# A change to a kernel

A Trainium2 kernel in raw Bass for eight cores. Each change is traced through the code before it is run; then its result is given, and at the end why.

## The inputs

From the reference program:

~~~python
kernel_name = 'mk_seq_preln_d1_jaxref_1024_e7882f'
def setup_inputs(seed: int = 0):
    np.random.seed(seed)
    _w = jnp.asarray
    def _L0_attn_setup():
        import jax, jax.numpy as jnp
        import numpy as np
        import math
        EMBED_DIM = 1024
        NUM_HEADS = 16
        NUM_KV_HEADS = 16
        DEPTH = 12
        HEAD_DIM = EMBED_DIM // NUM_HEADS // 2
        LAMBDA_INIT = 0.8 - 0.6 * math.exp(-0.3 * DEPTH)
        EPS = 1e-05
        THETA = 0.0001
        def rope(q):
            b, s, h, d = q.shape
            pos = jnp.arange(s, dtype=jnp.float32)[:, None]
            freq = 1.0 / THETA ** (2.0 * jnp.arange(d // 2, dtype=jnp.float32) / d)
            ang = pos * freq
            cos = jnp.cos(ang)[None, :, None, :].astype(q.dtype)
            sin = jnp.sin(ang)[None, :, None, :].astype(q.dtype)
            qr = q.reshape(b, s, h, d // 2, 2)
            q0, q1 = (qr[..., 0], qr[..., 1])
            out = jnp.stack([q0 * cos - q1 * sin, q0 * sin + q1 * cos], axis=-1)
            return out.reshape(q.shape)
        key = jax.random.key(seed)
        ks = jax.random.split(key, 10)
        d = EMBED_DIM
        sd = 1.0 / math.sqrt(d)
        return {'x': jax.random.normal(ks[0], (1, 2048, d), dtype=jnp.float32), 'Wq': jax.random.normal(ks[1], (d, d), dtype=jnp.float32) * sd, 'Wk': jax.random.normal(ks[2], (d, d), dtype=jnp.float32) * sd, 'Wv': jax.random.normal(ks[3], (d, d), dtype=jnp.float32) * sd, 'Wo': jax.random.normal(ks[4], (d, d), dtype=jnp.float32) * sd, 'lambda_q1': jax.random.normal(ks[5], (HEAD_DIM,), dtype=jnp.float32) * 0.1, 'lambda_k1': jax.random.normal(ks[6], (HEAD_DIM,), dtype=jnp.float32) * 0.1, 'lambda_q2': jax.random.normal(ks[7], (HEAD_DIM,), dtype=jnp.float32) * 0.1, 'lambda_k2': jax.random.normal(ks[8], (HEAD_DIM,), dtype=jnp.float32) * 0.1, 'subln_g': jnp.ones((2 * HEAD_DIM,), dtype=jnp.float32)}
    _L0_attn_in = _L0_attn_setup()
    def _L0_ffn_setup():
        import jax, jax.numpy as jnp
        import numpy as np
        B, S, D, E = (4, 4096, 1024, 8)
        key = jax.random.key(seed)
        ks = jax.random.split(key, 6)
        scale = 1.0 / np.sqrt(D)
        return {'tokens': jax.random.normal(ks[0], (B, S, D), dtype=jnp.float32), 'gate_w': jax.random.normal(ks[1], (D, E), dtype=jnp.float32) * scale, 'w0': jax.random.normal(ks[2], (D, D), dtype=jnp.float32) * scale, 'b0': jax.random.normal(ks[3], (D,), dtype=jnp.float32) * 0.01, 'w1': jax.random.normal(ks[4], (D, D), dtype=jnp.float32) * scale, 'b1': jax.random.normal(ks[5], (D,), dtype=jnp.float32) * 0.01}
    _L0_ffn_in = _L0_ffn_setup()
    _d = {
        "L0_attn_x": _L0_attn_in["x"],
        "L0_attn_Wq": _L0_attn_in["Wq"],
        "L0_attn_Wk": _L0_attn_in["Wk"],
        "L0_attn_Wv": _L0_attn_in["Wv"],
        "L0_attn_Wo": _L0_attn_in["Wo"],
        "L0_attn_lambda_q1": _L0_attn_in["lambda_q1"],
        "L0_attn_lambda_k1": _L0_attn_in["lambda_k1"],
        "L0_attn_lambda_q2": _L0_attn_in["lambda_q2"],
        "L0_attn_lambda_k2": _L0_attn_in["lambda_k2"],
        "L0_attn_subln_g": _L0_attn_in["subln_g"],
        "L0_ffn_gate_w": _L0_ffn_in["gate_w"],
        "L0_ffn_w0": _L0_ffn_in["w0"],
        "L0_ffn_b0": _L0_ffn_in["b0"],
        "L0_ffn_w1": _L0_ffn_in["w1"],
        "L0_ffn_b1": _L0_ffn_in["b1"],
    }
    _x0 = _d["L0_attn_x"]
    _d["L0_attn_x"] = jax.random.normal(jax.random.fold_in(jax.random.key(seed), 1), (4, 4096, 1024), dtype=_x0.dtype)
    del _x0
    return _d
~~~

## The kernel

This version passes the check below. Parts that the changes do not touch are left out, as marked.

~~~python
import numpy as np
import ml_dtypes
import concourse.bass as bass
import concourse.mybir as mybir
from concourse.bass_utils import run_bass_kernel_spmd
from contextlib import ExitStack
F32 = mybir.dt.float32
BF16 = mybir.dt.bfloat16
AF = mybir.ActivationFunctionType
ALU = mybir.AluOpType
AX = mybir.AxisListType
B, S, D = 4, 4096, 1024
QT = 2048
NT = 32
NCH = 8
LAMBDA_INIT = 0.8 - 0.6 * float(np.exp(-3.6))
EPS = 1e-5
SCALE = float(1.0 / np.sqrt(32.0))
NU = 32
US = 2 * NT
NTL = NU * US
RING = 8
SLOTS = (0, 6, 12, 22, 28, 34, 40, 46, 52, 58)
SS_STEP, NORM_STEP = 18, 20
class Count:
    def __init__(self):
        self.n = 0
    def up(self, by=1):
        self.n += by
        return self.n
def unit(u):
    if u < 16:
        return u // 2, u % 2
    return (u - 16, 2) if u < 24 else (u - 24, 3)
def key_seq(u, m):
    return (u // 2) * 2 + m if u < 16 else 2 * u - 16 + m
def key_end(ks):
    u = 2 * (ks // 2) + 1 if ks < 16 else 16 + (ks - 16) // 2
    return (2 * u + ks % 2 + 1) * NT
def value_seq(u):
    return u // 2 if u < 16 else u - 8
def value_end(vs):
    u = 2 * vs + 1 if vs < 8 else vs + 8
    return (2 * u + 2) * NT
def slot_of(ls):
    for k, at in enumerate(SLOTS):
        if at <= ls < at + 6:
            return k, ls - at
    return None, None
def side_of(u, k):
    if u < 12:
        q, s = u // 4 + 1, (u % 4) * 10 + k
        if s < 16:
            return ("k", q, s // 2, s % 2)
        if s < 24:
            return ("q", q, (s - 16) // 2, s % 2)
        return ("v", q, s - 24)
    for c, u0 in ((0, 16), (1, 20), (2, 25)):
        if u0 <= u < u0 + 4:
            return tail_of(c, (u - u0) * 10 + k)
    return None
def tail_of(c, s):
    if s < 8:
        return ("wo", c, s // 2, s % 2)
    if 9 <= s < 21:
        t, a = (s - 9) // 3, (s - 9) % 3
        return ("g", c, t) if a == 2 else ("t", c, t, a)
    if 21 <= s < 29:
        return ("e", c, 0, (s - 21) // 2, (s - 21) % 2)
    if 31 <= s < 39:
        return ("e", c, 1, (s - 31) // 2, (s - 31) % 2)
    return None
def tail_slot(u, k):
    for c, u0 in ((0, 16), (1, 20), (2, 25)):
        if u0 <= u < u0 + 4:
            return c, (u - u0) * 10 + k
    return None, None
def use_numbers():
    use, rot = {}, {}
    def add(label):
        use[label] = len(use)
        if label[0] in "kq" and label[-1] == 1:
            rot[label[:3]] = len(rot)
    for t in range(NT + 4):
        c, part = t // 4 - 1, t % 4
        if c < 0:
            continue
        if part == 0:
            add(("k", 0, c, 0))
            add(("k", 0, c, 1))
        elif part == 1 and c < 4:
            add(("q", 0, c, 0))
            add(("q", 0, c, 1))
        elif part >= 2:
            add(("v", 0, 2 * c + part - 2))
        if c == 4 and part == 1:
            add(("n", 0, 0))
            add(("n", 0, 2))
    add(("n", 0, 1))
    first = len(use)
    for u in range(NU + 1):
        for ls in range(US):
            k, ph = slot_of(ls)
            if ls == SS_STEP and u >= 1:
                add(("ss", u - 1))
            if ls == NORM_STEP and u < 12 and u % 4:
                add(("n", u // 4 + 1, u % 4 - 1))
            if u < NU and ph == 0 and side_of(u, k):
                add(side_of(u, k))
    last = len(use)
    for s in range(40):
        if tail_of(3, s):
            add(tail_of(3, s))
    return use, rot, first, last
USE, ROT, FIRST_MAIN, FIRST_END = use_numbers()
def stored_all(kind, q, b):
    return 32 * sum(1 for k, r in ROT.items() if k[:2] == (kind, q) and r % 2 == b)
def square_set(q, ev):
    if q == 0:
        return ((0, None), (0, ("n", 0, 0)), (1, None))[ev]
    return ((0, ("n", 0, 1) if q == 1 else ("n", q - 1, 2)),
            (1, ("n", 0, 2) if q == 1 else ("n", q - 1, 1)),
            (0, ("n", q, 0)))[ev]
def build_program():
    nc = bass.Bass("TRN2", target_bir_lowering=False)
    def din(name, shape, dt=F32):
        return nc.dram_tensor(name, shape, dt, kind="ExternalInput").ap()
    def dint(name, shape, dt=BF16):
        return nc.dram_tensor(name, shape, dt, kind="Internal").ap()
    x_d = din("x", [S, D])
    wk_d = din("wk", [D, D])
    wq_d = din("wq", [D, D])
    wv_d = din("wv", [D, D])
# ... lines 134 to 148 left out
    out_d = nc.dram_tensor("out", [QT, D], F32, kind="ExternalOutput").ap()
# ... lines 150 to 155 left out
    def sem(name):
        return st.enter_context(nc.semaphore(name))
    def sb(scope, name, shape, dt):
        return scope.enter_context(nc.sbuf_tensor(name, shape, dt))
    def ps(scope, name, shape, dt):
        return scope.enter_context(nc.psum_tensor(name, shape, dt))
# ... lines 162 to 164 left out
    s_wk = sem("s_wk")
    s_wq = sem("s_wq")
    s_wv = sem("s_wv")
# ... lines 168 to 175 left out
    s_pu = sem("s_pu")
# ... lines 177 to 204 left out
    s_ast = [[sem(f"s_ast{i}_{b}") for b in range(2)] for i in range(4)]
# ... lines 206 to 260 left out
    wk = sb(p1, "wk_s", [128, NCH * 256], BF16)
    wq = sb(p1, "wq_s", [128, NCH * 256], BF16)
    wv = sb(p1, "wv_s", [128, NCH * 256], BF16)
# ... lines 264 to 278 left out
    wo = sb(p2, "wo_s", [128, NCH * D], BF16)
# ... lines 280 to 308 left out
    PRO_BANKS = (psP, psX, psY, psZ, pr[0], pr[1])
    END_BANKS = (psP, pn[0], pn[1], pn[2], pn[3])
    def bank_of(label):
        k = USE[label]
        if k < FIRST_MAIN:
            return PRO_BANKS[k % 6]
        if k < FIRST_END:
            return psP
        return END_BANKS[(k - FIRST_END) % 5]
    def taken_before(label):
        k = USE[label]
        if k < FIRST_MAIN:
            return max(k - 5, 0)
        return k if k < FIRST_END else k - 4
    hT_v = hT.rearrange("p (c t) -> p c t", c=NCH)
    attn_v = attn_s.rearrange("(g p) t -> p g t", p=128)
    def sync_program(sp):
        for dst, src in ((identb, identb_d), (identf, identf_d), (onesblk, onesblk_d),
                         (ones32, ones32_d), (blk8, blk8_d), (gvec, gvec_d)):
            sp.dma_start(out=dst[:, :], in_=src[:, :]).then_inc(s_cst, 16)
        sp.dma_start(out=lamv[:, :], in_=lamv_d[0:1, :].partition_broadcast(128)).then_inc(s_cst, 16)
# ... lines 330 to 339 left out
        def load_keys(u, m):
            ks = key_seq(u, m)
            p = unit(u)[0]
            q, b = p // 2, ks % 3
            if ks == 0:
                sp.wait_ge(s_kz, 2)
            for i in range(2):
                if stored_all("k", q, i) > 0:
                    sp.wait_ge(s_kst[q][i], stored_all("k", q, i))
            if ks >= 3:
                sp.wait_ge(s_smm, key_end(ks - 3))
            for hd in range(2):
                m8 = 4 * (p % 2) + 2 * hd + m
                for e in range(2):
                    r = 64 * hd + 16 * e
                    sp.dma_start(out=Kb[b][r:r + 16, :], in_=K_s[q, e, m8 * 16:m8 * 16 + 16, :]
                                 ).then_inc(s_kld[b], 16)
        def load_values(u):
            vs, p = value_seq(u), unit(u)[0]
            for i in range(2):
                sp.wait_ge(s_vst[p // 2][i], 128)
            if vs >= 2:
                sp.wait_ge(s_satt, value_end(vs - 2))
            sp.dma_start(out=Vb[vs % 2][:, :], in_=V_s[p, :, :]).then_inc(s_vld[vs % 2], 16)
        def load_queries(u):
            p, qc = unit(u)
            q, b = p // 2, u % 3
            for i in range(2):
                if stored_all("q", q, i) > 0:
                    sp.wait_ge(s_qst[q][i], stored_all("q", q, i))
            sp.wait_ge(s_mst, 16 * (q + 1))
            if u >= 3:
                sp.wait_ge(s_smm, US * (u - 2))
            for m in range(2):
                for hd in range(2):
                    m8 = 4 * (p % 2) + 2 * hd + m
                    for e in range(2):
                        r = 64 * hd + 16 * e
                        sp.dma_start(out=Qb[b][m][r:r + 16, :],
                                     in_=Q_s[q, e, m8 * 16:m8 * 16 + 16, qc * 512:qc * 512 + 512]
                                     ).then_inc(s_qld[b], 16)
                    sp.dma_start(out=Qb[b][m][64 * hd + 32:64 * hd + 33, :],
                                 in_=M_s[q, m8:m8 + 1, :]).then_inc(s_qld[b], 16)
        def load_chunk(c):
            for b in range(2):
                if c >= 2 or b == c:
                    sp.wait_ge(s_ast[c][b], 128 if c < 2 else 64)
            if c == 0:
                sp.wait_ge(s_w2, 16)
            else:
                sp.wait_ge(s_pu, USE[("wo", c - 1, 3, 1)] + 1)
            sp.dma_start(out=attT.rearrange("p (g t) -> p g t", g=NCH)[:, :, :],
                         in_=attn_v[:, :, c * 512:(c + 1) * 512]).then_inc(s_atl, 16)
            for t in range(4):
                if c >= 1:
                    sp.wait_ge(s_y, 8 * (c - 1) + 4 + t + 1)
                r = c * 512 + t * 128
                sp.dma_start(out=x1[t][:, :], in_=x_d[r:r + 128, :]).then_inc(s_x1l[t], 16)
        for u in range(NU):
            new = u >= 16 or u % 2 == 0
            if new:
                load_keys(u, 0)
                load_values(u)
            load_queries(u)
            if new:
                load_keys(u, 1)
            if u in (16, 20, 25):
                load_chunk((u - 16) // 4)
        load_chunk(3)
        for t in range(4):
            sp.wait_ge(s_out[t], 64)
    def tensor_program(te):
        te.wait_ge(s_cst, 112)
        def open_use(label):
            if taken_before(label) > 0:
                te.wait_ge(s_pe, taken_before(label))
            return bank_of(label)
        def project(label, lo, hi):
            kind, q = label[0], label[1]
            bank = open_use(label) if lo == 0 else bank_of(label)
            if lo == 0:
                te.wait_ge({"k": s_wk, "q": s_wq, "v": s_wv}[kind], 16 * (q + 1))
            if kind == "v":
                for n in range(2 * lo, 2 * hi):
# ... lines 424 to 438 left out
        def norms(q, ev):
            bank = open_use(("n", q, ev))
            sq = (sqA, sqB)[square_set(q, ev)[0]]
            c0 = 4 if ev == 1 else 0
            te.wait_ge(s_sqv, ROT[("q", q, 3) if ev == 2 else ("k", q, c0 + 3)] + 1)
            for j in range(4):
                mm = te.matmul(bank[32 * j:32 * j + 32, :], blk8[:, :], sq[j][:, :],
                               start=True, stop=True, tile_position=(0, 32 * j),
                               skip_group_check=True)
            mm.then_inc(s_pu, 1)
# ... lines 449 to 508 left out
        def sum_tiles(k):
            n, j = k // NT, k % NT
            if j == 3 and n >= 1:
                te.wait_ge(s_zf, n)
            for q in range(4):
                p0 = (k - 3 + q) % RING * 1024
                for hd in range(2):
                    c0 = 64 * (q % 2) + 32 * hd
                    mm = te.matmul(psZ[c0:c0 + 32, :], ones32[:, :],
                                   pt[:, p0 + hd * 512:p0 + hd * 512 + 512],
                                   start=(j == 3 and q < 2), stop=(j == NT - 1 and q >= 2),
                                   tile_position=(0, c0), skip_group_check=True)
            mm.then_inc(s_zb, 1)
        def sum_squares(u):
            bank = open_use(("ss", u))
            te.wait_ge(s_csq, u + 1)
            te.matmul(bank[:, :], onesblk[:, :], xs[:, :], start=True, stop=True).then_inc(s_pu, 1)
# ... lines 526 to 558 left out
        def expert(label, lo, hi):
# ... lines 560 to 567 left out
            if hi == NCH:
                mm.then_inc(s_pu, 1)
        def side(label, lo, hi):
            kind = label[0]
            if kind in "kqv":
                project(label, lo, hi)
            elif kind == "wo":
                out_proj(label, lo, hi)
            elif kind == "t":
                turn_h2(label, lo, hi)
            elif kind == "g":
                gate(label, lo, hi)
            else:
                expert(label, lo, hi)
        for i in range(NTL + US):
# ... lines 583 to 589 left out
                    sum_tiles(k)
            if u >= 1 and ls == SS_STEP:
                sum_squares(u - 1)
            if u < 12 and u % 4 and ls == NORM_STEP:
                norms(u // 4 + 1, u % 4 - 1)
            slot, ph = slot_of(ls)
            if u < NU and slot is not None and ph < 4 and side_of(u, slot):
                side(side_of(u, slot), 2 * ph, 2 * ph + 2)
        te.wait_ge(s_se, NTL)
        for s in range(40):
            if tail_of(3, s):
                side(tail_of(3, s), 0, NCH)
    def vector_program(ve):
        dv = Count()
        def step(inst):
            inst.then_inc(s_dv, 1)
            ve.wait_ge(s_dv, dv.up())
# ... lines 607 to 626 left out
        def shift(t):
            a, o = t % 4, 2 * (t % 4)
            ve.wait_ge(s_rstd, t + 1)
            ve.tensor_scalar(rst[:, 8 + a:9 + a], mv[:, o:o + 1], rst[:, 4 + a:5 + a], -1.0,
                             op0=ALU.mult, op1=ALU.mult).then_inc(s_nmr, 1)
        def rotate(label):
            kind, q, c, e = label
            bank = bank_of(label)
            r = ROT[label[:3]]
            if q == 0:
                ve.wait_ge(s_tab[c // 2], 32)
            if r >= 1 and e == 0:
                ve.wait_ge(s_rt, r)
            ve.wait_ge(s_pu, USE[label] + 1)
            cs, sn = cosT[:, c * 512:c * 512 + 512], sinT[:, c * 512:c * 512 + 512]
            if e == 0:
                ve.tensor_tensor(tec[:, :], bank[:, :], cs, op=ALU.mult)
                ve.tensor_tensor(tes[:, :], bank[:, :], sn, op=ALU.mult).then_inc(s_pe, 1)
            else:
                ve.tensor_tensor(tos[:, :], bank[:, :], sn, op=ALU.mult)
                ve.tensor_tensor(toc[:, :], bank[:, :], cs, op=ALU.mult).then_inc(s_pe, 1)
# ... lines 648 to 655 left out
        def largest(q, ev):
            label = ("n", q, ev)
            ve.wait_ge(s_pu, USE[label] + 1)
            ve.reduce_max(red[:, :], bank_of(label)[:, :], axis=AX.X).then_inc(s_pe, 1)
            ve.wait_ge(s_pe, USE[label] + 1)
            for j in range(4):
                i = ve.tensor_copy(mx[:, 4 * ev + j:4 * ev + j + 1], red[32 * j:32 * j + 32, :])
            step(i)
        def shift_product():
            ve.reduce_max(mx[:, 12:13], mx[:, 0:8], axis=AX.X)
            step(ve.reduce_max(mx[:, 13:14], mx[:, 8:12], axis=AX.X))
            ve.tensor_tensor(mx[:, 14:15], mx[:, 12:13], mx[:, 13:14], op=ALU.mult).then_inc(s_mp, 1)
        def shift_row(q):
            ve.wait_ge(s_ms, q + 1)
            if q >= 1:
                ve.wait_ge(s_mst, 16 * q)
            ve.tensor_scalar(mrow[:, :], ones8[:, :], mx[0:8, 15:16], -1.0, op0=ALU.mult,
                             op1=ALU.mult).then_inc(s_mr, 1)
# ... lines 674 to 697 left out
        def take_group(n):
            ve.wait_ge(s_satt, (n + 1) * NT)
            step(ve.tensor_copy(xs[:, :], psX[:, :]))
            ve.tensor_tensor(asum[:, :], xs[:, :], psY[:, :], op=ALU.add).then_inc(s_xy, 1)
            ve.wait_ge(s_zb, (n + 1) * NT // 4)
            step(ve.tensor_copy(zc[:, :], psZ[:, :]))
            ve.tensor_tensor(zs[:, :], zc[0:64, :], psZ[64:128, :], op=ALU.add).then_inc(s_zf, 1)
            ve.wait_ge(s_zf, n + 1)
        def invert(part):
            i = ve.reciprocal(zc[0:64, part * 128:part * 128 + 128], zs[:, part * 128:part * 128 + 128])
            if part == 3:
                step(i)
        def spread():
            for part in range(4):
                h0 = 32 * (part // 2)
                i = ve.tensor_copy(zrep[32 * part:32 * part + 32, :], zc[h0:h0 + 32, :])
            step(i)
        def first_map(u):
            ve.wait_ge(s_xy, 2 * u + 1)
            step(ve.tensor_tensor(t1[u % 2][:, :], asum[:, :], zrep[:, :], op=ALU.mult))
# ... lines 718 to 724 left out
        def mean_square(u):
            ve.wait_ge(s_pu, USE[("ss", u)] + 1)
            ve.tensor_scalar(ubuf[:, :], bank_of(("ss", u))[:, :], 1.0 / 64, float(EPS),
                             op0=ALU.mult, op1=ALU.add).then_inc(s_cu, 1)
            ve.wait_ge(s_cu, u + 1)
            ve.nop().then_inc(s_pe, 1)
        def finish_unit(u):
            ve.wait_ge(s_cr, u + 1)
            if u >= 2:
                p, qc = unit(u - 2)
                ve.wait_ge(s_ast[qc][u % 2], 16 * (p + 1 if qc < 2 else p // 2 + 1))
            ve.scalar_tensor_tensor(anbuf[u % 2][:, :], t1[u % 2][:, :], gg[:, 0:1], ubuf[:, :],
                                    op0=ALU.mult, op1=ALU.mult).then_inc(s_can, 1)
        def add_residual(label):
            _, c, t, h = label
            ve.wait_ge(s_pu, USE[label] + 1)
            ve.wait_ge(s_x1l[t], 16 * (c + 1))
            ve.tensor_tensor(x1[t][:, h * 512:h * 512 + 512], bank_of(label)[:, :],
                             x1[t][:, h * 512:h * 512 + 512], op=ALU.add).then_inc(s_pe, 1)
        def keep_turned(label):
            _, c, t, a = label
            ve.wait_ge(s_pu, USE[label] + 1)
            if 4 * c + t >= 2:
                ve.wait_ge(s_h2t, 2 * (4 * c + t - 2) + a + 1)
            ve.tensor_copy(h2f[t % 2][:, a * 512:a * 512 + 512], bank_of(label)[:, :]
                           ).then_inc(s_pe, 1)
        def keep_logits(label):
            _, c, t = label
            ve.wait_ge(s_pu, USE[label] + 1)
            ve.tensor_copy(lg[:, 8 * t:8 * t + 8], bank_of(label)[:, 0:8]).then_inc(s_pe, 1)
        def keep_expert(label):
            _, c, e, t, h = label
            ve.wait_ge(s_pu, USE[label] + 1)
            if e == 0 and c >= 1 and h == 0:
                ve.wait_ge(s_out[t], 16 * c)
            if e == 1:
                ve.wait_ge(s_y, 8 * c + t + 1)
            ve.tensor_tensor(zb[t][:, h * 512:h * 512 + 512], bank_of(label)[:, :],
                             bbc[e][:, h * 512:h * 512 + 512], op=ALU.add).then_inc(s_pe, 1)
        def take(label):
            kind = label[0]
            if kind in "kq":
                rotate(label)
            elif kind == "v":
                keep_values(label)
            elif kind == "wo":
                add_residual(label)
            elif kind == "t":
                keep_turned(label)
            elif kind == "g":
                keep_logits(label)
            else:
                keep_expert(label)
        def stats2(c, t):
            ve.wait_ge(s_pe, USE[("wo", c, t, 1)] + 1)
            ve.bn_stats(bst[:, 0:6], x1[t][:, 0:512])
            step(ve.bn_stats(bst[:, 6:12], x1[t][:, 512:1024]))
            step(ve.bn_aggr(mv[:, 2 * t:2 * t + 2], bst[:, 0:12]))
            if t == 3:
                ve.tensor_scalar(rst[:, 0:4], mv[:, 0:8].rearrange("p (t k) -> p t k", k=2)[:, :, 1],
                                 float(EPS), None, op0=ALU.add).then_inc(s_v2, 1)
        def normalize2(c, t):
            ve.wait_ge(s_r2, c + 1)
            if 4 * c + t >= 2:
                ct = (c, t - 2) if t >= 2 else (c - 1, t + 2)
                ve.wait_ge(s_pu, USE[("t", ct[0], ct[1], 1)] + 1)
            ve.tensor_scalar(h2[t % 2][:, :], x1[t][:, :], mv[:, 2 * t:2 * t + 1], rst[:, 4 + t:5 + t],
                             op0=ALU.subtract, op1=ALU.mult).then_inc(s_h2, 1)
        def first_choice(c):
            lg3 = lg.rearrange("p (t e) -> p t e", e=8)
            ve.wait_ge(s_pe, USE[("g", c, 3)] + 1)
            step(ve.reduce_max(gs[:, 0:4], lg3, axis=AX.X))
            m1 = gs[:, 0:4].unsqueeze(2).to_broadcast([128, 4, 8])
            ve.tensor_tensor(lgd.rearrange("p (t e) -> p t e", e=8)[:, :, :], lg3, m1,
                             op=ALU.subtract).then_inc(s_g1, 1)
            ve.tensor_tensor(gs[:, 4:8], lg3[:, :, 0], gs[:, 0:4], op=ALU.is_equal)
            step(ve.tensor_tensor(lgm.rearrange("p (t e) -> p t e", e=8)[:, :, :], lg3, m1,
                                  op=ALU.is_equal))
            step(ve.scalar_tensor_tensor(lgm[:, :], lgm[:, :], -1e30, lg[:, :], op0=ALU.mult,
                                         op1=ALU.add))
            lgm3 = lgm.rearrange("p (t e) -> p t e", e=8)
            step(ve.reduce_max(gs[:, 8:12], lgm3, axis=AX.X))
            ve.tensor_tensor(gs[:, 12:16], lgm3[:, :, 1], gs[:, 8:12], op=ALU.is_equal)
            ve.tensor_tensor(gs[:, 16:20], gs[:, 8:12], gs[:, 0:4], op=ALU.subtract
                             ).then_inc(s_g2, 1)
        def gate_factors(c):
            ve.wait_ge(s_ge, 2 * c + 2)
            step(ve.reduce_sum(gs[:, 20:24], lgd.rearrange("p (t e) -> p t e", e=8)[:, :, :], axis=AX.X))
            step(ve.reciprocal(gs[:, 24:28], gs[:, 20:24]))
            ve.tensor_tensor(gs[:, 32:36], gs[:, 4:8], gs[:, 24:28], op=ALU.mult)
            step(ve.tensor_tensor(gs[:, 28:32], gs[:, 12:16], gs[:, 40:44], op=ALU.mult))
            step(ve.tensor_tensor(gs[:, 36:40], gs[:, 28:32], gs[:, 24:28], op=ALU.mult))
        def add_expert(c, e, t):
            ve.wait_ge(s_sil, 8 * c + 4 * e + t + 1)
            dst = (x1[t], zb[t])[e]
            ve.scalar_tensor_tensor(dst[:, :], zb[t][:, :], gs[:, 32 + 4 * e + t:33 + 4 * e + t],
                                    x1[t][:, :], op0=ALU.mult, op1=ALU.add).then_inc(s_y, 1)
        def after(c, s):
            if s < 8 and s % 2 == 1:
                stats2(c, s // 2)
            if s >= 8 and s <= 17 and (s - 8) % 3 == 0:
                normalize2(c, (s - 8) // 3)
            if s == 20:
                first_choice(c)
            if s == 22:
                gate_factors(c)
            if s in (29, 39):
                for t in range(4):
                    add_expert(c, (s - 29) // 10, t)
        for i in range(NTL + US):
            u, ls = i // US, i % US
            if ls == 1 and u >= 1:
                take_group(2 * u - 1)
            if ls == 33 and u < NU:
                take_group(2 * u)
            slot, ph = slot_of(ls)
            if u < NU and ph == 3 and side_of(u, slot):
                take(side_of(u, slot))
            if u < NU and ph == 5 and tail_slot(u, slot)[0] is not None:
                after(*tail_slot(u, slot))
            if (ls in (4, 5, 6, 7) and u >= 1) or (ls in (38, 39, 40, 41) and u < NU):
                invert((ls - 4) % 34)
            if (ls == 8 and u >= 1) or (ls == 42 and u < NU):
# ... lines 848 to 851 left out
                first_map(u)
            if ls == SS_STEP and u >= 1:
                mean_square(u - 1)
            if ls == NORM_STEP and u < 12 and u % 4:
                largest(u // 4 + 1, u % 4 - 1)
                if u % 4 == 3:
                    shift_product()
            if ls == 27 and u >= 1:
                finish_unit(u - 1)
            if ls == 28 and u < 12 and u % 4 == 3:
                shift_row(u // 4 + 1)
        for s in range(40):
            if tail_of(3, s):
                take(tail_of(3, s))
            after(3, s)
    def scalar_program(sc):
        sc.wait_ge(s_lam, 1)
# ... lines 869 to 884 left out
        def keep_turned(t):
            sc.wait_ge(s_tr, t + 1)
            sc.copy(hT_v[:, :, t * 128:(t + 1) * 128],
                    trb[t % 2].rearrange("p (c f) -> p c f", c=NCH)[:, :, :]).then_inc(s_ht, 1)
# ... lines 889 to 896 left out
        keep_turned(NT - 1)
        def shift_root(q):
            sc.wait_ge(s_mp, q + 1)
            sc.activation(mx[:, 14:15], mx[:, 14:15], AF.Ln).then_inc(s_ml, 1)
            sc.wait_ge(s_ml, q + 1)
            sc.activation(mx[:, 15:16], mx[:, 14:15], AF.Exp, scale=0.5).then_inc(s_ms, 1)
        def inverse_root(u):
            sc.wait_ge(s_cu, u + 1)
            sc.activation(ubuf[:, :], ubuf[:, :], AF.Ln).then_inc(s_cl, 1)
            sc.wait_ge(s_cl, u + 1)
            sc.activation(ubuf[:, :], ubuf[:, :], AF.Exp, scale=-0.5).then_inc(s_cr, 1)
        def rstd2(c):
            sc.wait_ge(s_v2, c + 1)
            sc.activation(rst[:, 8:12], rst[:, 0:4], AF.Ln).then_inc(s_l2, 1)
            sc.wait_ge(s_l2, c + 1)
            sc.activation(rst[:, 4:8], rst[:, 8:12], AF.Exp, scale=-0.5).then_inc(s_r2, 1)
        def gate_exp(c):
            sc.wait_ge(s_g1, c + 1)
            sc.activation(lgd[:, :], lgd[:, :], AF.Exp).then_inc(s_ge, 1)
            sc.wait_ge(s_g2, c + 1)
            sc.activation(gs[:, 40:44], gs[:, 16:20], AF.Exp).then_inc(s_ge, 1)
        def silu(c, e, t):
            sc.wait_ge(s_pe, USE[("e", c, e, t, 1)] + 1)
            sc.activation(zb[t][:, :], zb[t][:, :], AF.Silu).then_inc(s_sil, 1)
        def between(c, s):
            if s == 8:
                rstd2(c)
            if s == 21:
                gate_exp(c)
            if s in (29, 39):
                for t in range(4):
                    silu(c, (s - 29) // 10, t)
        shift_root(0)
        sc.wait_ge(s_pe, FIRST_MAIN)
        for i in range(NTL + US):
# ... lines 932 to 938 left out
                              AF.Exp, scale=SCALE).then_inc(s_se, 1)
            if ls == 23 and u >= 1:
                inverse_root(u - 1)
            if ls == 25 and u < 12 and u % 4 == 3:
                shift_root(u // 4 + 1)
            slot, ph = slot_of(ls)
            if u < NU and ph == 2 and tail_slot(u, slot)[0] is not None:
                between(*tail_slot(u, slot))
        for s in range(40):
            between(3, s)
    def gpsimd_program(gp):
        def load_weights(q):
            for kind, dst, src, done in (("k", wk, wk_d, s_wk), ("q", wq, wq_d, s_wq),
                                         ("v", wv, wv_d, s_wv)):
                if q >= 1:
                    last = {"k": ("k", q - 1, 7, 1), "q": ("q", q - 1, 3, 1), "v": ("v", q - 1, 15)}
                    gp.wait_ge(s_pu, USE[last[kind]] + 1)
                gp.dma_start(out=dst.rearrange("p (c f) -> p c f", c=NCH)[:, :, :],
                             in_=src.rearrange("(c p) f -> p c f", p=128)[:, :, q * 256:q * 256 + 256]
                             ).then_inc(done, 16)
        load_weights(0)
        for b in range(3):
            gp.memset(Kb[b][:, :], 0.0)
            for m in range(2):
# ... lines 963 to 970 left out
        stored = [None, None]
        def rotate(kind, q, c):
            r = ROT[(kind, q, c)]
            b = r % 2
            done = (s_kst if kind == "k" else s_qst)[q][b]
            gp.wait_ge(s_pe, USE[(kind, q, c, 1)] + 1)
            if stored[b] is not None:
                gp.wait_ge(stored[b][0], stored[b][1])
            gp.tensor_tensor(Est[b][:, :], tec[:, :], tos[:, :], op=ALU.subtract).then_inc(s_re, 1)
            gp.tensor_tensor(Ost[b][:, :], tes[:, :], toc[:, :], op=ALU.add).then_inc(s_rt, 1)
            gp.wait_ge(s_re, r + 1)
            gp.wait_ge(s_rt, r + 1)
            dram = K_s if kind == "k" else Q_s
            for e, src in ((0, Est[b]), (1, Ost[b])):
                gp.dma_start(out=dram[q, e, :, c * 512:c * 512 + 512], in_=src[:, :]
                             ).then_inc(done, 16)
            n = stored[b][1] if stored[b] is not None and stored[b][0] is done else 0
            stored[b] = (done, n + 32)
            ev = 2 if kind == "q" else c // 4
            if c % 4 == 0 and square_set(q, ev)[1]:
                gp.wait_ge(s_pu, USE[square_set(q, ev)[1]] + 1)
            sq = (sqA, sqB)[square_set(q, ev)[0]][c % 4]
            gp.tensor_tensor(sqe[:, :], Est[b][:, :], Est[b][:, :], op=ALU.mult)
            gp.tensor_tensor(sqo[:, :], Ost[b][:, :], Ost[b][:, :], op=ALU.mult).then_inc(s_sqt, 1)
            gp.wait_ge(s_sqt, r + 1)
            gp.tensor_tensor(sq[:, :], sqe[:, :], sqo[:, :], op=ALU.add).then_inc(s_sqv, 1)
            gp.wait_ge(s_sqv, r + 1)
        def store_values(q, vt):
            b = vt % 2
            gp.wait_ge(s_pe, USE[("v", q, vt)] + 1)
            gp.dma_start(out=V_s.rearrange("r p f -> p r f")[:, 2 * q:2 * q + 2, vt * 256:vt * 256 + 256],
                         in_=vst[b].rearrange("p (r f) -> p r f", r=2)[:, :, :]
                         ).then_inc(s_vst[q][b], 16)
        def store_row(q):
            gp.wait_ge(s_mr, q + 1)
            gp.dma_start(out=M_s[q, :, :], in_=mrow[:, :]).then_inc(s_mst, 16)
# ... lines 1007 to 1010 left out
            store_values(0, 2 * c)
            store_values(0, 2 * c + 1)
        store_row(0)
        load_weights(1)
        def store_unit(u):
            p, qc = unit(u)
            gp.wait_ge(s_can, u + 1)
            gp.dma_start(out=attn_s[p * 128:(p + 1) * 128, qc * 512:qc * 512 + 512],
                         in_=anbuf[u % 2][:, :]).then_inc(s_ast[qc][u % 2], 16)
        def load_last_weights():
            gp.wait_ge(s_pe, USE[("v", 3, 15)] + 1)
            for i in range(2):
                gp.wait_ge(s_vst[3][i], 128)
                gp.wait_ge(s_kst[3][i], 128)
                gp.wait_ge(s_qst[3][i], 64)
            gp.wait_ge(s_mst, 64)
            for dst, src in ((wo, wo_d), (wT[0], w0_d), (wT[1], w1_d)):
                gp.dma_start(out=dst.rearrange("p (c f) -> p c f", c=NCH)[:, :, :],
                             in_=src.rearrange("(c p) f -> p c f", p=128)).then_inc(s_w2, 16)
            for dst, src in ((bbc[0], b0_d), (bbc[1], b1_d)):
                gp.dma_start(out=dst[:, :], in_=src[0:1, :].partition_broadcast(128)).then_inc(s_w2, 16)
            gp.dma_start(out=gwf.rearrange("p (c e) -> p c e", c=NCH)[:, :, :],
                         in_=gw_d.rearrange("(c p) e -> p c e", p=128)).then_inc(s_w2, 16)
        def cast_turned(c, t, a):
            gp.wait_ge(s_pe, USE[("t", c, t, a)] + 1)
            if c >= 1 and a == 0:
                gp.wait_ge(s_pu, USE[("e", c - 1, 1, t, 1)] + 1)
            gp.tensor_copy(h2T[t][:, a * 512:a * 512 + 512], h2f[t % 2][:, a * 512:a * 512 + 512]
                           ).then_inc(s_h2t, 1)
        def store_out(c, t):
            r = c * 512 + t * 128
            gp.wait_ge(s_y, 8 * c + 4 + t + 1)
            gp.dma_start(out=out_d[r:r + 128, :], in_=zb[t][:, :]).then_inc(s_out[t], 16)
        for u in range(NU + 1):
            for slot in range(10):
                label = side_of(u, slot) if u < NU else None
                if label and label[0] in "kq" and label[3] == 1:
                    rotate(label[0], label[1], label[2])
                if label and label[0] == "v":
                    store_values(label[1], label[2])
                if label and label[0] == "t":
                    cast_turned(label[1], label[2], label[3])
                if slot == 4 and u >= 1:
                    store_unit(u - 1)
                if slot == 5 and u < 12 and u % 4 == 3:
                    store_row(u // 4 + 1)
                c, s = tail_slot(u, slot)
                if s == 39:
                    for t in range(4):
                        store_out(c, t)
            if u in (3, 7):
                load_weights(u // 4 + 2)
            if u == 11:
                load_last_weights()
        for t in range(4):
            for a in range(2):
# ... lines 1067 to 1071 left out
        def _(sync):
            sync_program(sync)
        @block.tensor
        def _(tensor):
            tensor_program(tensor)
        @block.vector
        def _(vector):
            vector_program(vector)
        @block.scalar
        def _(scalar):
            scalar_program(scalar)
        @block.gpsimd
        def _(gpsimd):
            gpsimd_program(gpsimd)
    st.close()
    return nc
def _rope_tables():
    d = 32
    e = (2.0 * np.arange(d // 2, dtype=np.float32) / np.float32(d)).astype(np.float32)
    freq = (np.float32(1.0) / (np.float32(0.0001) ** e)).astype(np.float32)
    pos = np.arange(S, dtype=np.float32)[:, None]
    ang = (pos * freq[None, :]).astype(np.float32)
    return np.cos(ang).astype(np.float32), np.sin(ang).astype(np.float32)
def _quads(w):
    v = w.reshape(D, 4, 8, 16, 2).transpose(0, 1, 4, 2, 3)
    return np.ascontiguousarray(v.reshape(D, D))
_NC_CACHE = {}
def kernel(L0_attn_x, L0_attn_Wq, L0_attn_Wk, L0_attn_Wv, L0_attn_Wo,
           L0_attn_lambda_q1, L0_attn_lambda_k1, L0_attn_lambda_q2, L0_attn_lambda_k2,
           L0_attn_subln_g, L0_ffn_gate_w, L0_ffn_w0, L0_ffn_b0, L0_ffn_w1, L0_ffn_b1):
    def f32(a):
        return np.ascontiguousarray(np.asarray(a, dtype=np.float32))
# ... lines 1104 to 1108 left out
    shared = {
# ... lines 1110 to 1113 left out
        "gvec": np.tile(f32(L0_attn_subln_g), 2).reshape(128, 1), "lamv": lamv,
# ... lines 1115 to 1117 left out
        "blk8": np.tile(np.kron(np.eye(8, dtype=np.float32), np.ones((16, 1), dtype=np.float32)),
# ... lines 1119 to 1124 left out
    for core in range(8):
        b, qh = core // 2, core % 2
        order = np.concatenate([np.arange(qh * QT, (qh + 1) * QT),
                                np.arange((1 - qh) * QT, (2 - qh) * QT)])
        m = dict(shared)
        m["x"] = np.ascontiguousarray(x[b][order])
        m["cosT"] = np.ascontiguousarray(np.tile(cosT[order].T, (8, 1))).astype(ml_dtypes.bfloat16)
        m["sinT"] = np.ascontiguousarray(np.tile(sinT[order].T, (8, 1))).astype(ml_dtypes.bfloat16)
# ... lines 1133 to 1140 left out
~~~

## The check

Each version is built for the chip and then run in the instruction-level simulator with its race detector on. The run must end, and the outputs must be finite and agree with the reference within bounds. A version can fail by a data race, a semaphore race, a deadlock, NaN or inf, wrong values, a read of memory that it has not written, or a refusal by the build. The simulator fills memory that was never written with NaN and refuses most reads of bytes that still belong to an earlier tile. The race detector takes semaphore waits and drains, with what follows from them, as order. Queue order serves between TensorE's matmuls and transposes, except in the row-tile case below; on another engine it does not order a compute instruction's write after an earlier compute instruction's read, whatever the distance. It also counts as data races, when nothing orders them, two engines on one PSUM bank and 32-partition quadrant, reads included; two matmuls from different row tiles of one tiling mode into one bank and quadrant; and two Pool instructions in which different Q7 cores both read or both write the same 16 partitions, the cores being counted from each operand's start partition. A wait on an engine's compute instruction covers its earlier compute instructions. Most reads of SBUF or PSUM bytes last written under another tensor's name are refused, padding included.

## Change 1, to the kernel above

~~~diff
--- before.py
+++ after.py
@@ -20,7 +20,7 @@
 US = 2 * NT
 NTL = NU * US
 RING = 8
-SLOTS = (0, 6, 12, 22, 28, 34, 40, 46, 52, 58)
+BURSTS = (0, 3, 6, 9, 12, 15, 23, 27, 31, 35, 39, 43, 47, 51, 55, 59)
 SS_STEP, NORM_STEP = 18, 20
 class Count:
     def __init__(self):
@@ -28,53 +28,76 @@
     def up(self, by=1):
         self.n += by
         return self.n
+def unit_order():
+    order = [(p, qc) for p in range(4) for qc in range(3)]
+    order += [(p, qc) for qc in range(2) for p in (4, 5)]
+    order += [(p, qc) for qc in range(2) for p in (6, 7)]
+    order += [(p, 2) for p in range(4, 8)]
+    order += [(p, 3) for p in range(8)]
+    return order
+ORDER = unit_order()
+FRESH = [u == 0 or ORDER[u][0] != ORDER[u - 1][0] for u in range(32)]
+TAIL_AT = (19 * 8, 19 * 8 + 34, 19 * 8 + 68)
+CHUNK_AT = {19: 0, 23: 1, 27: 2}
 def unit(u):
-    if u < 16:
-        return u // 2, u % 2
-    return (u - 16, 2) if u < 24 else (u - 24, 3)
+    return ORDER[u]
+def load_number(u):
+    return sum(FRESH[:u + 1]) - 1
+def last_unit(n):
+    return max(u for u in range(NU) if load_number(u) == n)
 def key_seq(u, m):
-    return (u // 2) * 2 + m if u < 16 else 2 * u - 16 + m
+    return 2 * load_number(u) + m
 def key_end(ks):
-    u = 2 * (ks // 2) + 1 if ks < 16 else 16 + (ks - 16) // 2
-    return (2 * u + ks % 2 + 1) * NT
+    return (2 * last_unit(ks // 2) + ks % 2 + 1) * NT
 def value_seq(u):
-    return u // 2 if u < 16 else u - 8
+    return load_number(u)
 def value_end(vs):
-    u = 2 * vs + 1 if vs < 8 else vs + 8
-    return (2 * u + 2) * NT
-def slot_of(ls):
-    for k, at in enumerate(SLOTS):
-        if at <= ls < at + 6:
-            return k, ls - at
+    return (2 * last_unit(vs) + 2) * NT
+def chunk_stored(qc, b, u):
+    return 16 * sum(1 for v in range(u + 1) if ORDER[v][1] == qc and v % 2 == b)
+def burst_of(ls):
+    return (BURSTS.index(ls) // 2, BURSTS.index(ls) % 2) if ls in BURSTS else (None, None)
+def norm_of(u):
+    if u < 15 and u % 5 in (1, 2, 3):
+        return (u // 5 + 1, u % 5 - 1)
+    return None
+def side_of(u, k):
+    g = 8 * u + k
+    if g < 120:
+        q, s = g // 40 + 1, g % 40
+        if s < 16:
+            return (("k", q, s // 2, s % 2),)
+        if s < 24:
+            return (("q", q, (s - 16) // 2, s % 2),)
+        return (("v", q, s - 24),)
+    for c in range(3):
+        if 0 <= g - TAIL_AT[c] < 34:
+            return tail_of(c, g - TAIL_AT[c])
+    return ()
+def tail_slot(u, k):
+    for c in range(3):
+        if 0 <= 8 * u + k - TAIL_AT[c] < 34:
+            return c, 8 * u + k - TAIL_AT[c]
     return None, None
-def side_of(u, k):
-    if u < 12:
-        q, s = u // 4 + 1, (u % 4) * 10 + k
-        if s < 16:
-            return ("k", q, s // 2, s % 2)
-        if s < 24:
-            return ("q", q, (s - 16) // 2, s % 2)
-        return ("v", q, s - 24)
-    for c, u0 in ((0, 16), (1, 20), (2, 25)):
-        if u0 <= u < u0 + 4:
-            return tail_of(c, (u - u0) * 10 + k)
-    return None
 def tail_of(c, s):
     if s < 8:
-        return ("wo", c, s // 2, s % 2)
-    if 9 <= s < 21:
-        t, a = (s - 9) // 3, (s - 9) % 3
-        return ("g", c, t) if a == 2 else ("t", c, t, a)
-    if 21 <= s < 29:
-        return ("e", c, 0, (s - 21) // 2, (s - 21) % 2)
-    if 31 <= s < 39:
-        return ("e", c, 1, (s - 31) // 2, (s - 31) % 2)
-    return None
-def tail_slot(u, k):
-    for c, u0 in ((0, 16), (1, 20), (2, 25)):
-        if u0 <= u < u0 + 4:
-            return c, (u - u0) * 10 + k
-    return None, None
+        return (("wo", c, s // 2, s % 2),)
+    if 9 <= s < 15:
+        pair = []
+        for h in (2 * (s - 9), 2 * (s - 9) + 1):
+            pair.append(("g", c, h // 3) if h % 3 == 2 else ("t", c, h // 3, h % 3))
+        return tuple(pair)
+    if 15 <= s < 23:
+        return (("e", c, 0, (s - 15) // 2, (s - 15) % 2),)
+    if 24 <= s < 32:
+        return (("e", c, 1, (s - 24) // 2, (s - 24) % 2),)
+    return ()
+def part_of(labels, half):
+    if len(labels) == 2:
+        return labels[half], 0, NCH
+    if len(labels) == 1:
+        return labels[0], 4 * half, 4 * half + 4
+    return None, 0, 0
 def use_numbers():
     use, rot = {}, {}
     def add(label):
@@ -100,17 +123,19 @@
     first = len(use)
     for u in range(NU + 1):
         for ls in range(US):
-            k, ph = slot_of(ls)
+            k, half = burst_of(ls)
             if ls == SS_STEP and u >= 1:
                 add(("ss", u - 1))
-            if ls == NORM_STEP and u < 12 and u % 4:
-                add(("n", u // 4 + 1, u % 4 - 1))
-            if u < NU and ph == 0 and side_of(u, k):
-                add(side_of(u, k))
+            if ls == NORM_STEP and norm_of(u):
+                add(("n",) + norm_of(u))
+            if u < NU and k is not None:
+                label, lo, hi = part_of(side_of(u, k), half)
+                if label and lo == 0:
+                    add(label)
     last = len(use)
-    for s in range(40):
-        if tail_of(3, s):
-            add(tail_of(3, s))
+    for s in range(34):
+        for label in tail_of(3, s):
+            add(label)
     return use, rot, first, last
 USE, ROT, FIRST_MAIN, FIRST_END = use_numbers()
 def stored_all(kind, q, b):
@@ -382,8 +407,7 @@
                                  in_=M_s[q, m8:m8 + 1, :]).then_inc(s_qld[b], 16)
         def load_chunk(c):
             for b in range(2):
-                if c >= 2 or b == c:
-                    sp.wait_ge(s_ast[c][b], 128 if c < 2 else 64)
+                sp.wait_ge(s_ast[c][b], chunk_stored(c, b, NU - 1))
             if c == 0:
                 sp.wait_ge(s_w2, 16)
             else:
@@ -396,15 +420,15 @@
                 r = c * 512 + t * 128
                 sp.dma_start(out=x1[t][:, :], in_=x_d[r:r + 128, :]).then_inc(s_x1l[t], 16)
         for u in range(NU):
-            new = u >= 16 or u % 2 == 0
+            new = FRESH[u]
             if new:
                 load_keys(u, 0)
                 load_values(u)
             load_queries(u)
             if new:
                 load_keys(u, 1)
-            if u in (16, 20, 25):
-                load_chunk((u - 16) // 4)
+            if u in CHUNK_AT:
+                load_chunk(CHUNK_AT[u])
         load_chunk(3)
         for t in range(4):
             sp.wait_ge(s_out[t], 64)
@@ -590,15 +614,17 @@
                     sum_tiles(k)
             if u >= 1 and ls == SS_STEP:
                 sum_squares(u - 1)
-            if u < 12 and u % 4 and ls == NORM_STEP:
-                norms(u // 4 + 1, u % 4 - 1)
-            slot, ph = slot_of(ls)
-            if u < NU and slot is not None and ph < 4 and side_of(u, slot):
-                side(side_of(u, slot), 2 * ph, 2 * ph + 2)
+            if u < NU and ls == NORM_STEP and norm_of(u):
+                norms(norm_of(u)[0], norm_of(u)[1])
+            slot, half = burst_of(ls)
+            if u < NU and slot is not None:
+                label, lo, hi = part_of(side_of(u, slot), half)
+                if label:
+                    side(label, lo, hi)
         te.wait_ge(s_se, NTL)
-        for s in range(40):
-            if tail_of(3, s):
-                side(tail_of(3, s), 0, NCH)
+        for s in range(34):
+            for label in tail_of(3, s):
+                side(label, 0, NCH)
     def vector_program(ve):
         dv = Count()
         def step(inst):
@@ -732,7 +758,7 @@
             ve.wait_ge(s_cr, u + 1)
             if u >= 2:
                 p, qc = unit(u - 2)
-                ve.wait_ge(s_ast[qc][u % 2], 16 * (p + 1 if qc < 2 else p // 2 + 1))
+                ve.wait_ge(s_ast[qc][u % 2], chunk_stored(qc, u % 2, u - 2))
             ve.scalar_tensor_tensor(anbuf[u % 2][:, :], t1[u % 2][:, :], gg[:, 0:1], ubuf[:, :],
                                     op0=ALU.mult, op1=ALU.mult).then_inc(s_can, 1)
         def add_residual(label):
@@ -822,26 +848,31 @@
         def after(c, s):
             if s < 8 and s % 2 == 1:
                 stats2(c, s // 2)
-            if s >= 8 and s <= 17 and (s - 8) % 3 == 0:
-                normalize2(c, (s - 8) // 3)
-            if s == 20:
+            if s == 8:
+                normalize2(c, 0)
+                normalize2(c, 1)
+            if s in (9, 11):
+                normalize2(c, (s - 5) // 2)
+            if s == 15:
                 first_choice(c)
-            if s == 22:
+            if s == 18:
                 gate_factors(c)
-            if s in (29, 39):
+            if s in (23, 32):
                 for t in range(4):
-                    add_expert(c, (s - 29) // 10, t)
+                    add_expert(c, (s - 23) // 9, t)
         for i in range(NTL + US):
             u, ls = i // US, i % US
             if ls == 1 and u >= 1:
                 take_group(2 * u - 1)
             if ls == 33 and u < NU:
                 take_group(2 * u)
-            slot, ph = slot_of(ls)
-            if u < NU and ph == 3 and side_of(u, slot):
-                take(side_of(u, slot))
-            if u < NU and ph == 5 and tail_slot(u, slot)[0] is not None:
-                after(*tail_slot(u, slot))
+            slot, half = burst_of(ls)
+            if u < NU and slot is not None:
+                label, lo, hi = part_of(side_of(u, slot), half)
+                if label and hi == NCH:
+                    take(label)
+                if half == 1 and tail_slot(u, slot)[0] is not None:
+                    after(*tail_slot(u, slot))
             if (ls in (4, 5, 6, 7) and u >= 1) or (ls in (38, 39, 40, 41) and u < NU):
                 invert((ls - 4) % 34)
             if (ls == 8 and u >= 1) or (ls == 42 and u < NU):
@@ -852,17 +883,17 @@
                 first_map(u)
             if ls == SS_STEP and u >= 1:
                 mean_square(u - 1)
-            if ls == NORM_STEP and u < 12 and u % 4:
-                largest(u // 4 + 1, u % 4 - 1)
-                if u % 4 == 3:
+            if u < NU and ls == NORM_STEP and norm_of(u):
+                largest(norm_of(u)[0], norm_of(u)[1])
+                if norm_of(u)[1] == 2:
                     shift_product()
             if ls == 27 and u >= 1:
                 finish_unit(u - 1)
-            if ls == 28 and u < 12 and u % 4 == 3:
-                shift_row(u // 4 + 1)
-        for s in range(40):
-            if tail_of(3, s):
-                take(tail_of(3, s))
+            if ls == 28 and u < NU and norm_of(u) and norm_of(u)[1] == 2:
+                shift_row(norm_of(u)[0])
+        for s in range(34):
+            for label in tail_of(3, s):
+                take(label)
             after(3, s)
     def scalar_program(sc):
         sc.wait_ge(s_lam, 1)
@@ -921,11 +952,11 @@
         def between(c, s):
             if s == 8:
                 rstd2(c)
-            if s == 21:
+            if s == 16:
                 gate_exp(c)
-            if s in (29, 39):
+            if s in (23, 32):
                 for t in range(4):
-                    silu(c, (s - 29) // 10, t)
+                    silu(c, (s - 23) // 9, t)
         shift_root(0)
         sc.wait_ge(s_pe, FIRST_MAIN)
         for i in range(NTL + US):
@@ -939,24 +970,24 @@
                               AF.Exp, scale=SCALE).then_inc(s_se, 1)
             if ls == 23 and u >= 1:
                 inverse_root(u - 1)
-            if ls == 25 and u < 12 and u % 4 == 3:
-                shift_root(u // 4 + 1)
-            slot, ph = slot_of(ls)
-            if u < NU and ph == 2 and tail_slot(u, slot)[0] is not None:
+            if ls == 25 and u < NU and norm_of(u) and norm_of(u)[1] == 2:
+                shift_root(norm_of(u)[0])
+            slot, half = burst_of(ls)
+            if u < NU and half == 0 and tail_slot(u, slot)[0] is not None:
                 between(*tail_slot(u, slot))
-        for s in range(40):
+        for s in range(34):
             between(3, s)
     def gpsimd_program(gp):
-        def load_weights(q):
-            for kind, dst, src, done in (("k", wk, wk_d, s_wk), ("q", wq, wq_d, s_wq),
-                                         ("v", wv, wv_d, s_wv)):
-                if q >= 1:
-                    last = {"k": ("k", q - 1, 7, 1), "q": ("q", q - 1, 3, 1), "v": ("v", q - 1, 15)}
-                    gp.wait_ge(s_pu, USE[last[kind]] + 1)
-                gp.dma_start(out=dst.rearrange("p (c f) -> p c f", c=NCH)[:, :, :],
-                             in_=src.rearrange("(c p) f -> p c f", p=128)[:, :, q * 256:q * 256 + 256]
-                             ).then_inc(done, 16)
-        load_weights(0)
+        def load_weight(kind, q):
+            dst, src, done = {"k": (wk, wk_d, s_wk), "q": (wq, wq_d, s_wq), "v": (wv, wv_d, s_wv)}[kind]
+            if q >= 1:
+                last = {"k": ("k", q - 1, 7, 1), "q": ("q", q - 1, 3, 1), "v": ("v", q - 1, 15)}
+                gp.wait_ge(s_pu, USE[last[kind]] + 1)
+            gp.dma_start(out=dst.rearrange("p (c f) -> p c f", c=NCH)[:, :, :],
+                         in_=src.rearrange("(c p) f -> p c f", p=128)[:, :, q * 256:q * 256 + 256]
+                         ).then_inc(done, 16)
+        for kind in "kqv":
+            load_weight(kind, 0)
         for b in range(3):
             gp.memset(Kb[b][:, :], 0.0)
             for m in range(2):
@@ -1011,7 +1042,8 @@
             store_values(0, 2 * c)
             store_values(0, 2 * c + 1)
         store_row(0)
-        load_weights(1)
+        for kind in "kqv":
+            load_weight(kind, 1)
         def store_unit(u):
             p, qc = unit(u)
             gp.wait_ge(s_can, u + 1)
@@ -1042,25 +1074,25 @@
             gp.wait_ge(s_y, 8 * c + 4 + t + 1)
             gp.dma_start(out=out_d[r:r + 128, :], in_=zb[t][:, :]).then_inc(s_out[t], 16)
         for u in range(NU + 1):
-            for slot in range(10):
-                label = side_of(u, slot) if u < NU else None
-                if label and label[0] in "kq" and label[3] == 1:
-                    rotate(label[0], label[1], label[2])
-                if label and label[0] == "v":
-                    store_values(label[1], label[2])
-                if label and label[0] == "t":
-                    cast_turned(label[1], label[2], label[3])
-                if slot == 4 and u >= 1:
+            for slot in range(8):
+                for label in side_of(u, slot) if u < NU else ():
+                    if label[0] in "kq" and label[3] == 1:
+                        rotate(label[0], label[1], label[2])
+                    if label[0] == "v":
+                        store_values(label[1], label[2])
+                    if label[0] == "t":
+                        cast_turned(label[1], label[2], label[3])
+                if slot == 3 and u >= 1:
                     store_unit(u - 1)
-                if slot == 5 and u < 12 and u % 4 == 3:
-                    store_row(u // 4 + 1)
+                if slot == 4 and u < NU and norm_of(u) and norm_of(u)[1] == 2:
+                    store_row(norm_of(u)[0])
                 c, s = tail_slot(u, slot)
-                if s == 39:
+                if s == 33:
                     for t in range(4):
                         store_out(c, t)
-            if u in (3, 7):
-                load_weights(u // 4 + 2)
-            if u == 11:
+            if u < 10 and u % 5 in (1, 2, 4):
+                load_weight({1: "k", 2: "q", 4: "v"}[u % 5], u // 5 + 2)
+            if u == 14:
                 load_last_weights()
         for t in range(4):
             for a in range(2):
~~~

### Trace

1. Hunks in order.
 - `SLOTS` becomes `BURSTS`: eight slots of two bursts.
 - `ORDER`, `FRESH`, `TAIL_AT`, `CHUNK_AT`: new unit order and tail places. Also `key_seq`/`key_end`/`value_seq`/`value_end` (Kb, Vb reuse; s_smm, s_satt), `chunk_stored` (s_ast), `norm_of`, `side_of`, `tail_of` (34 steps, paired t/g), `part_of`.
 - `use_numbers`: order of the uses of psP (s_pu, s_pe).
 - `load_chunk`, sync loop: s_ast values, where attT and x1 load.
 - Tensor loop: `side` by halves or pairs in psP.
 - Vector: `finish_unit` wait, `after` places (mv, rst, h2, gs, lgd, zb), loop.
 - Scalar: `between` at 8, 16, 23, 32.
 - Pool: `load_weight` per kind, slot placement, last weights at u=14.

2. Units. `ORDER` gives u0-11 = pairs 0..3 with qc 0,1,2; u12-15 = (4,0),(5,0),(4,1),(5,1); u16-19 the same for 6,7; u20-23 = (4..7,2); u24-31 = (0..7,3). All 32 pairs occur once. FRESH holds at 0,3,6,9 and every u from 12: 24 loads. First trip: keys 0,1 at u=0. At u=3, m=1 is ks=3, waiting `key_end(0)` = (2*2+0+1)*32 = 160, the end of map 0 in unit 2, the last user of Kb[0]. Values of load 2 (u=6) wait `value_end(0)` = 6*32 = 192, unit 2's end. At u=23, m=1 waits map 0 of unit 22. Each wait lies before the unit that needs the load, so neither overwrite nor cycle. score_tile and value_tile are left out; the printed helpers remain a consistent numbering.

3. Are the projections ready? Quad 1 takes g 0..39 (u 0-4), quad 2 u 5-9, quad 3 u 10-14. First users are u=6 (p=2), u=12 (p=4), u=16 (p=6). Row maxima: keys c 0..3 fill u=0, `norm_of(1)`=(1,0); c 4..7 fill u=1, norm at u=2; queries fill u=2, norm at u=3, where product, root, row and `store_row` share the test `norm_of(u)[1] == 2`. `norms` waits s_sqv for rotations issued a unit earlier. Square-set reuse: query c=0 ends in u=2 slot 1 and waits ("n",1,0), issued at u=1 step 20. Ordered.

4. Order of uses in psP. `taken_before` in the main part demands s_pe >= k, so TensorE, Vector and `use_numbers` must agree. Bursts pair as (0,3),(6,9),(12,15),(23,27),...,(55,59); SS at 18 and NORM at 20 fall between 15 and 23, so never inside an open accumulation. In a single slot half 0 is lo=0, hi=4 and half 1 hi=8, where `take` runs. In a paired slot each half is a whole use (0,8), taken at once. `use_numbers` adds on lo==0 in the same sequence. No number slips.

5. Can TensorE and Vector block each other over the tighter bursts? TensorE opening at ls 6 waits the take at ls 3, behind `take_group` at ls 1, which needs the trailing value and sum tiles. The old code opened at ls 6 after a take at ls 3, so that requirement on the left-out lag is identical. At the other boundary ls 39 waits the take at 35, behind `take_group` at 33: six iterations from 33, against five from 1 to 6, so looser. A paired half at ls 3 waits only ls 0, and at 35 only ls 31, both ahead of their group. No new cycle.

6. Tail order. s 0..7 are wo; s=7 ends with stats2(c,3), giving s_v2. Scalar `between(c,8)` in half 0 gives s_r2; Vector half 1 normalizes t=0,1. Pairs: s=9 t(0,0),t(0,1); s=10 g0,t(1,0); s=11 t(1,1),g1; s=12 t(2,0),t(2,1); s=13 g2,t(3,0); s=14 t(3,1),g3. normalize2(c,2) at s=9 waits t(c,0,1), its own half just taken. normalize2(c,3), `(11-5)//2`, waits t(c,1,1) from half 0 of s=11. For c>=1, t=0,1 wait the previous chunk's turns 2,3. h2 is therefore never overwritten early or read unwritten.

7. Does h2f wrap safely? `keep_turned` waits s_h2t for the cast of t-2, three slots earlier. Pool runs casts before `store_unit` in slot 3, which needs Vector ls 27. For c=1, s=9 is g=195, u=24 slot 3: the casts come first, and the next wait on them is s=12, slot 6. A gate's read of h2f[t%2] precedes the turn of t+2 in s_pu. Gate and expert are partly left out; their use numbers keep the order.

8. Gating and experts. `first_choice` at s=15 waits g3's s_pe; `gate_exp` at 16; `gate_factors` at 18; silu and add at 23. e1 runs 24..31, its zb write waiting s_y; silu, add at 32; store at 33. Is gs[32:40] overwritten in chunk c+1 while add_expert(c) reads it? Vector had to wait s_x1l in wo(c+1), and that load waited s_y up to 8c+8. That chain settles the same-engine write after read. lgd is covered by the `step` after its reduce.

9. Scalar gap: c=1, s=23 is g=209, u=26 slot 1, ls 6, waiting Vector's take at ls 3, behind take_group at ls 1. Scalar's Exp of the iteration precedes `between`, and TensorE's iteration-6 tiles precede its burst. Step 5's lag suffices.

10. Chunks. Chunk 0's units are 0,3,6,9,12,13,16,17: four of each parity, wait 64; unit 17 is stored in u=18, before tail 0 at u=19 slot 0. Chunk 1 ends at unit 19, stored in u=20. `load_chunk(1)` at u=23 needs s_y from s=32, g=184, u=23 slot 0 (ls 3); tail 1's wo starts at slot 2. Chunk 2: s=32 of c=1 is g=218, u=27 slot 2; wo at slot 4. Chunk 2's tail ends at g=253, u=31 slot 5. Sync has issued its own unit's loads already, and later loads wait only on finished work. Could s_ast be met by the wrong store? `chunk_stored(qc, u % 2, u - 2)` counts stores of one parity, each issued after the previous same-parity store was awaited. That is the Trainium skill's DMA rule of not letting two transfers in flight fill one wait.

11. Pool weights. `load_weight("k",2)` after u=1 waits k(1,7,1), issued in u=1; q after u=2; v after u=4; quad 2 starts at u=5. Quad 3 likewise at 6, 7, 9. load_last_weights at u=14 follows v(3,15), all stores and s_mst 64, so the shared space is free; chunk 0's loads also follow unit 17's store, issued later on Pool.

12. End part: 34 steps on TensorE, Vector and Scalar, with labels per step on TensorE and Vector. The last main use is ss(31) in psP; the first end use follows s_atl only if the left-out part of out_proj waits it, as s_atl's sole evident purpose. Chunk 3's load follows unit 31's store, hence that use's take.

13. Weighing: every printed wait names an increment issued earlier and counted rightly. The riskiest access is anbuf and attn_s under the new order, closed by the `chunk_stored` waits in `finish_unit` and `load_chunk`; the next is the lag at ls 6, closed by the unchanged ls 3 to ls 6 spacing. The forecast is a pass, with the left-out lines as residual risk.

Verdict before the run: it passes the check (chance of passing: 85 in 100).

### Result

The version passed the check. It also gave the right result on a Trainium2 chip.

## Why change 1 passed

A near version deadlocked:

~~~text
DeadlockException: Deadlock detected!
simulate(): machine quiescent with 5 timeline(s) still parked — deadlock:
  Core 0: PE waits for SP, SP waits for PE.
  Core 0: PE is stuck at I-18434 (EventSemaphore, just before kernel.py:557): s_atl (Sem184) is 0 and must be >= 16. SP I-681 (DMACopy, kernel.py:415) would add 16, but comes 28 instructions after I-653, where SP is stuck; 3 more instructions would add to it.
  Core 0: SP is stuck at I-653 (EventSemaphore, just before kernel.py:388): s_satt (Sem166) is 1215 and must be >= 1216. PE I-18448 (Matmult, kernel.py:527) would add 1, but comes 14 instructions after I-18434, where PE is stuck; 832 more instructions would add to it.
[cut]
~~~

From that version to this one:

~~~diff
--- before.py
+++ after.py
@@ -39,5 +39,5 @@
 FRESH = [u == 0 or ORDER[u][0] != ORDER[u - 1][0] for u in range(32)]
 TAIL_AT = (19 * 8, 19 * 8 + 34, 19 * 8 + 68)
-CHUNK_AT = {20: 0, 24: 1, 28: 2}
+CHUNK_AT = {19: 0, 23: 1, 27: 2}
 def unit(u):
     return ORDER[u]
~~~

The place that the near version broke is where SP issues `load_chunk`. PE's first `out_proj` of chunk 0 falls at unit 19, iteration 0 (`TAIL_AT` begins at 19 * 8), and the message puts PE there waiting on `s_atl`. That count comes from SP, in program order, so nothing SP waits for before it may lie behind that point on PE.

With `CHUNK_AT = {19: 0, 23: 1, 27: 2}` SP first does unit 19's loads. The latest of those waits are `key_end(20)` = (2*18+0+1)*32 = 1184 on `s_smm` and `value_end(9)` = (2*17+2)*32 = 1152 on `s_satt`: the end of unit 18's first map and the end of unit 17. `load_chunk(0)` then needs unit 17's store, made during unit 18.

With 20, SP first did `load_values(20)`: load 12, so `value_end(10)` = (2*18+2)*32 = 1216. The message shows exactly that wait at 1215, with the missing matmul 14 instructions behind PE's stop. The rule comes from the message: each in-order stream waited for a count lying behind the other's wait. Entries 23 and 27 likewise issue the loads of chunks 1 and 2 in the unit where their tails begin (slot 2 of unit 23, slot 4 of unit 27); the near version's 24 and 28 were never reached in that run.

The trace in hindsight. The forecast was right. Step 10 decided it, since it set `load_chunk` against the tail's start, but it closed the real hazard with a false sentence: "later loads wait only on finished work". `load_values(20)` waits for 1216, reached on PE only after the chunk 0 tail has begun, and `load_keys(20, 1)` waits for `key_end(22)` = (2*19+1)*32 = 1248, inside unit 19. They are harmless only because they follow `load_chunk(0)`. Step 13 then named `anbuf` and `attn_s` as the riskiest access and passed over `CHUNK_AT`.

Step 2's "nor cycle" has the same gap: the near version makes the same loads with the same waits and deadlocked, because SP also issues `load_chunk` in order among them. The other recounted numbers stand. Step 12 rests on the left-out part of `out_proj`; the message shows the `s_atl` wait there for chunk 0. Steps 5 and 9 rest on a left-out lag, settled for this version by the simulator and the chip.

To carry over. When a load on an in-order queue is moved, compute the count of every wait ahead of it on that queue and check that nothing each count needs, on any engine, lies behind the wait for the load; do the same for the loads that now follow it on the queue.
